# A change to a kernel

A Trainium2 kernel in raw Bass. Each change is traced through the code before it is run; then its result is given, and at the end why.

## The inputs

From the reference program:

~~~python
kernel_name = 'mk_gnn_preln_d2_gnn_r8_5d7da8'
~~~

The reference program's inputs, by name, type and shape:

~~~text
x: float32 [6250, 512]
src: int32 [100000]
dst: int32 [100000]
edge_attr_4: float32 [100000, 4]
edge_attr_8: float32 [100000, 8]
L0_gnn_W0: float32 [512, 512]
L0_gnn_b0: float32 [512]
L0_gnn_lw0: float32 [512, 512]
L0_gnn_lb0: float32 [512]
L0_gnn_g0: float32 [512]
L0_gnn_be0: float32 [512]
L0_gnn_W1: float32 [512, 512]
L0_gnn_b1: float32 [512]
L0_gnn_lw1: float32 [512, 512]
L0_gnn_lb1: float32 [512]
L0_gnn_g1: float32 [512]
L0_gnn_be1: float32 [512]
L0_gnn_pw: float32 [512, 512]
L0_gnn_pb: float32 [512]
L1_gnn_W_up0: float32 [128, 128]
L1_gnn_W_up1: float32 [128, 128]
L1_gnn_W_mlp1: float32 [8, 64]
L1_gnn_W_mlp2: float32 [64, 64]
L1_gnn_W_mlp3: float32 [64, 64]
L1_gnn_W_mlp4: float32 [64, 512]
L1_gnn_W_out0: float32 [256, 128]
L1_gnn_W_out1: float32 [256, 128]
~~~

## The kernel

This version passes the check below. Parts that the changes do not touch are left out, as marked.

~~~python
from contextlib import ExitStack
import concourse.bass as bass
from concourse import mybir
P = 128
N, D, E = 6250, 512, 100000
NW = (N + P - 1) // P
NPAD = NW * P
TAIL = N - (NW - 1) * P
NT = 784
NG = NT // 2
NB = 8
NK = 6
NV = 4
BT = 4
LAG = 1
NU = 4
KC = D // P
HID = 64
RB = 8
EPS = 1e-5
SILU_2MOM = 1.679177
AVG = 10.0
ALU = mybir.AluOpType
ACT = mybir.ActivationFunctionType
# ... lines 25 to 28 left out
X = mybir.AxisListType.X
def build(nc, a, out):
    with ExitStack() as ctx:
        def sb(name, shape, dt=F32):
            return ctx.enter_context(nc.sbuf_tensor(name, shape, dt))
        def sem(name):
            return ctx.enter_context(nc.semaphore(name))
        def dram(name, shape, dt=F32):
            return nc.dram_tensor(name, shape, dt).ap()
# ... lines 38 to 45 left out
        bank = [ctx.enter_context(nc.psum_tensor(f"bank{i}", [P, D], F32)) for i in range(8)]
        src_i = sb("src_i", [P, NT + BT], I32)
        dst_f = sb("dst_f", [P, NT])
        y_t = sb("y_t", [P, NT * 4])
# ... lines 50 to 65 left out
        W = {k: dense_w[:, i, :, :] for i, k in enumerate(("W0", "lw0", "W1", "lw1", "pw"))}
# ... lines 67 to 72 left out
        bia = {k: sb("v_" + k, [P, D]) for k in ("b1", "lb1", "g1", "be1", "pb")}
        ring = sb("ring", [P, NK * BT * D])
        ring_h = ring[:, :].bitcast(F16).rearrange("p (b k n) -> p b k n", b=NK, k=BT)
        for i, k in enumerate(("b0", "g0", "be0")):
            bia[k] = ring[:, 10752 + i * D:10752 + (i + 1) * D]
# ... lines 78 to 110 left out
        ohp_b = ohp[:, :, :, :].rearrange("p (b a) k n -> p b (a k) n", b=NV)
        ring_b = ring[:, :].bitcast(F16).rearrange("p (b k h n) -> p b k h n", b=NK, k=BT, h=2)
        idx_b = sb("idx", [P, NK, BT], I32)
        idx = idx_b[:, :, :].rearrange("p b (a k) -> p (b a) k", k=2)
        tw = sb("tw", [P, 2 * D], F16)
# ... lines 116 to 118 left out
        AT = sb("AT", [P, 8, P])
# ... lines 120 to 144 left out
        def s(name):
            return sem(name)
# ... lines 147 to 161 left out
        n_g, n_hi, n_tr, n_ht, n_mm, n_hl = (s("norm_affine_ready"), s("norm_table_high"), s("norm_turned"),
                                             s("norm_transposed"), s("norm_projected"), s("norm_loop_ready"))
        hl_st = [s(f"loop0_stored{i}") for i in range(2)]
        sq_ready, sq_sum, nrm_max, nrm_root = (s("squares_ready"), s("squares_summed"), s("column_norm_ready"),
                                               s("column_norm_root"))
        def peeled(eng, stages):
            depth = max(d for d, _ in stages)
            for w in range(depth + 1):
                for d, f in stages:
                    if w - d >= 0:
                        f(w - d)
            with eng.Fori(depth + 1, NW) as w:
                for d, f in stages:
                    f(w - d)
            for w in range(NW, NW + depth):
                for d, f in stages:
                    if w - d < NW:
                        f(w - d)
        def tiles(eng, stages):
            depth = max(d for d, _ in stages)
            first = depth + depth % 2 + 2
            def at(tile):
                for d, f in stages:
                    if 0 <= tile - d < NW:
                        f(tile - d, (tile - d) // 2, (tile - d) % 2)
            for tile in range(first):
                at(tile)
            with eng.Fori(first // 2, NW // 2) as j:
                for b in range(2):
                    for d, f in stages:
                        f(j * 2 + (b - d), j + (b - d) // 2, (b - d) % 2)
            for tile in range(NW - NW % 2, NW + depth):
                at(tile)
        def before(eng, sm, tile, back=2):
            if not isinstance(tile, int) or tile >= back:
                eng.wait_ge(sm, tile - (back - 1))
        def after(eng, sm, w, per=1):
            if isinstance(w, int):
                if w > 0:
                    eng.wait_ge(sm, w * per)
            else:
                eng.wait_ge(sm, w * per)
        def looped(eng, body, n):
            body(0)
            with eng.Fori(1, n) as i:
                body(i)
        def rows(t, w):
            return t[w * P:(w + 1) * P, :] if isinstance(w, int) else t[bass.ds(w * P, P), :]
        def col(t, w):
            return t[:, w:w + 1] if isinstance(w, int) else t[:, bass.ds(w, 1)]
        def window_range(eng, w):
            at = w * 2
            if isinstance(w, int):
                la, ha = rng[0:1, at:at + 1], rng[0:1, at + 1:at + 2]
            else:
                la, ha = rng[0:1, bass.ds(at, 1)], rng[0:1, bass.ds(w * 2 + 1, 1)]
            return eng.value_load(la, min_val=0, max_val=NG - 2), eng.value_load(ha, min_val=2, max_val=NG)
        def block_range(eng, w):
            if isinstance(w, int):
                la, ha = rngb[0:1, 0, w:w + 1], rngb[0:1, 1, w:w + 1]
            else:
                la, ha = rngb[0:1, 0, bass.ds(w, 1)], rngb[0:1, 1, bass.ds(w, 1)]
            return eng.value_load(la, min_val=0, max_val=NT // BT - 1), eng.value_load(ha, min_val=1, max_val=NT // BT)
        def pick(eng, sel, lo, hi, body):
            if hi - lo == 1:
                body(lo)
                return
            mid = (lo + hi) // 2
            with eng.If(sel < mid):
                pick(eng, sel, lo, mid, body)
            with eng.Else():
                pick(eng, sel, mid, hi, body)
        def over_windows(eng, window):
            window(0)
            window(1)
            with eng.Fori(2, NW - 1) as w:
                window(w)
            window(NW - 1)
        block = ctx.enter_context(nc.Block())
        def gcn_sems(L):
            names = ("used", "idx_ready", "onehot", "arrived", "sum_done", "self_in", "hl_in", "y_read",
                     "relu_done", "stats", "std", "scale")
            if L == 0:
                names += ("r_stored", "tab_stored", "hl_stored", "tn", "h1_ready", "turned", "at_ready", "dense_done",
                          "high", "tab_ready", "hl_ready")
            else:
                names += ("r0_in", "xs_ready", "xs_turned", "xT_ready", "proj_done", "x_in", "x1_ready", "x1_stored",
                          "h_ready", "h_turned", "hT_ready", "up_done", "up_ready", "up_stored")
            S = {k: s(f"gcn{L}_{k}") for k in names}
            S["got"] = [s(f"gcn{L}_gathered{k}") for k in range(NK)]
            return S
        G = [gcn_sems(0), gcn_sems(1)]
        w_bank = [[bank[2], bank[3]], [bank[7], bank[5]]]
        m_bank = [bank[4], bank[6]]
        M = {k: s("tp_" + k) for k in (
            "idx_ready", "w_done", "w13", "t2", "q0", "p2", "u_used", "w_read", "onehot", "seg_done",
            "sum_done", "mA", "mB", "turned", "mT_a", "mT_b", "o_done", "x1_in", "out_ready", "stored")}
        M["got"] = [s(f"tp_gathered{k}") for k in range(NU)]
        M["hid_in"] = [s(f"tp_hidden_in{k}") for k in range(2)]
        @block.sync
        def _(sp):
            for t, k in ((src_i[:, 0:NT], "src_t"), (dst_i, "dst_t"), (dst_g, "dst_g"), (y_t[:, :], "ea_t")):
                sp.dma_start(t, a[k]).then_inc(s_edge, 16)
            for k in bia:
                sp.dma_start(bia[k][:, :], a[k].rearrange("(a d) -> a d", a=1).broadcast_to([P, D])).then_inc(s_small, 16)
            sp.dma_start(wup[:, 0, :], a["W_up0"]).then_inc(s_small, 16)
            sp.dma_start(wup[:, 1, :], a["W_up1"]).then_inc(s_small, 16)
            sp.dma_start(wo[:, 0:2, :], a["W_out0"].rearrange("(c p) n -> p c n", p=P)).then_inc(s_small, 16)
            sp.dma_start(wo[:, 2:4, :], a["W_out1"].rearrange("(c p) n -> p c n", p=P)).then_inc(s_small, 16)
            sp.wait_ge(s_wz, 3)
            for t, k, n in ((w1, "W_mlp1", RB), (w2, "W_mlp2", HID), (w3, "W_mlp3", HID)):
                for h in range(2):
                    sp.dma_start(t[h * n:(h + 1) * n, h * HID:(h + 1) * HID], a[k]).then_inc(s_small, 16)
            for h in range(2):
                for c, f in enumerate((0, 2, 1, 3)):
                    sp.dma_start(w4[h * HID:(h + 1) * HID, c * P:(c + 1) * P],
                                 a["W_mlp4"][:, f * P:(f + 1) * P]).then_inc(s_small, 16)
            sp.wait_ge(s_gext, 1)
            sp.dma_start(ext_d.rearrange("a (p q) -> p a q", q=4), ext[:, :, :]).then_inc(s_extst, 16)
            for k in W:
                sp.dma_start(W[k][:, :, :], a[k].rearrange("(c p) n -> p c n", p=P)).then_inc(s_big, 16)
            sp.wait_ge(s_extst, 16)
            sp.dma_start(extb[:, :, :], ext_d.rearrange("(o a) g -> o a g", o=1).broadcast_to([NW, 2, NG])).then_inc(s_extld, 16)
            def load_x(tile, q, b):
                before(sp, n_h, tile)
                if isinstance(tile, int) and tile == NW - 1:
                    sp.dma_start(xin[0:TAIL, b, :], a["x"][N - TAIL:N, :]).then_inc(x_in[b], 16)
                else:
                    sp.dma_start(xin[:, b, :], rows(a["x"], tile)).then_inc(x_in[b], 16)
            def store_table(tile, q, b):
                sp.wait_ge(n_out, tile + 1)
                sp.dma_start(rows(tab_d[0], tile), tout[:, b, :]).then_inc(t_st[b], 16)
                sp.wait_ge(n_hl, tile + 1)
                sp.dma_start(rows(hl_d[0], tile), hl_out[b][:, :]).then_inc(hl_st[b], 16)
            sp.wait_ge(s_rcol, 1)
            sp.dma_start(rng_d, rcol_i[:, :]).then_inc(s_rst, 16)
            sp.wait_ge(s_rst, 16)
            sp.dma_start(rng[:, :], rng_d.rearrange("(o w) k -> o (w k)", o=1).broadcast_to([P, 2 * NW])).then_inc(s_rld, 16)
            tiles(sp, [(0, load_x), (8, store_table)])
            for b in range(2):
                sp.wait_ge(t_st[b], 16 * (NW // 2 + 1 - b))
                sp.wait_ge(hl_st[b], 16 * (NW // 2 + 1 - b))
            for L in range(2):
                S = G[L]
                def load_self(w, S=S, L=L):
                    after(sp, S["sum_done"], w)
                    sp.dma_start(tw[:, :], rows(tab_d[L], w)).then_inc(S["self_in"], 16)
                def load_hl(w, S=S, L=L):
                    after(sp, S["y_read"], w)
                    sp.dma_start(hlw[:, :], rows(hl_d[L], w)).then_inc(S["hl_in"], 16)
                def store_r(w, S=S):
                    sp.wait_ge(S["relu_done"], w + 1)
                    sp.dma_start(rows(r0_d, w), r[:, :]).then_inc(S["r_stored"], 16)
                def store_tab(w, S=S):
                    sp.wait_ge(S["tab_ready"], w + 1)
                    sp.dma_start(rows(tab_d[1], w), tout[:, 0, :]).then_inc(S["tab_stored"], 16)
                def store_hl(w, S=S):
                    sp.wait_ge(S["hl_ready"], w + 1)
                    sp.dma_start(rows(hl_d[1], w), agg[:, :]).then_inc(S["hl_stored"], 16)
                def load_r0(w, S=S):
                    after(sp, S["xs_ready"], w)
                    sp.dma_start(r0w[:, :], rows(r0_d, w)).then_inc(S["r0_in"], 16)
                def load_x(w, S=S):
                    after(sp, S["x1_ready"], w)
                    if isinstance(w, int) and w == NW - 1:
                        sp.dma_start(xw[0:TAIL, :], a["x"][N - TAIL:N, :]).then_inc(S["x_in"], 16)
                    else:
                        sp.dma_start(xw[:, :], rows(a["x"], w)).then_inc(S["x_in"], 16)
                def store_x1(w, S=S):
                    sp.wait_ge(S["x1_ready"], w + 1)
                    sp.dma_start(rows(x1_d, w), x1[:, :]).then_inc(S["x1_stored"], 16)
                def store_up(w, S=S):
                    sp.wait_ge(S["up_ready"], w + 1)
                    sp.dma_start(rows(up_d, w), uo[:, :]).then_inc(S["up_stored"], 16)
# ... lines 336 to 346 left out
            sp.reg_mov(c, 1)
            def hidden(w):
                lo, hi = window_range(sp, w)
                with sp.Fori(lo, hi) as g:
                    n = sp.snap(c)
                    def load(b):
                        sp.wait_ge(M["w_done"], n)
                        sp.reg_add(c, c, 1)
                        sp.dma_start(hid[:, b, :], hid_d[bass.ds(g, 1), :, :].rearrange("g p e -> p (g e)")).then_inc(
                            M["hid_in"][b], 16)
                    pick(sp, sp.snap(n % 2), 0, 2, load)
            def load_x1(w):
                after(sp, M["out_ready"], w)
                sp.dma_start(xw[:, :], rows(x1_d, w)).then_inc(M["x1_in"], 16)
            def store_out(w):
                sp.wait_ge(M["out_ready"], w + 1)
                if isinstance(w, int) and w == NW - 1:
                    sp.dma_start(out[N - TAIL:N, :], x1[0:TAIL, :]).then_inc(M["stored"], 16)
                else:
                    sp.dma_start(rows(out, w), x1[:, :]).then_inc(M["stored"], 16)
            peeled(sp, [(0, hidden), (2, store_out), (1, load_x1)])
            sp.wait_ge(M["stored"], 16 * NW)
        @block.gpsimd
        def _(g_):
            g_.iota(iota_i[:, :], [[1, P]], base=0, channel_multiplier=0).then_inc(s_cst, 1)
            g_.iota(pid_i[:, :], [[1, 1]], base=0, channel_multiplier=1).then_inc(s_cst, 1)
            g_.iota(asc_i[:, :], [[1, NG]], base=1, channel_multiplier=0).then_inc(s_cst, 1)
            g_.iota(wlo_i[:, :], [[1, 1]], base=0, channel_multiplier=P).then_inc(s_cst, 1)
            g_.memset(eps[:, :], EPS).then_inc(s_cst, 1)
            g_.memset(zeros[:, :], 0.0).then_inc(s_cst, 1)
            g_.memset(src_i[:, NT:], 0).then_inc(s_cst, 1)
            g_.memset(ones, 1.0).then_inc(s_cst, 1)
            g_.memset(w1[:, :], 0.0).then_inc(s_wz, 1)
            g_.memset(w2[:, :], 0.0).then_inc(s_wz, 1)
            g_.memset(w3[:, :], 0.0).then_inc(s_wz, 1)
            def affine(tile, q, b):
                g_.wait_ge(n_t, tile + 1)
                g_.tensor_tensor(tn[:, b, :], tn[:, b, :], bia["g0"][:, :], ALU.mult)
                g_.drain()
                before(g_, n_tr, tile)
                g_.tensor_tensor(t32[:, b, :], tn[:, b, :], bia["be0"][:, :], ALU.add).then_inc(n_g, 1)
            tiles(g_, [(0, affine)])
            def gathers(S, table, name, buffers, ring_v, idx_t):
                c = g_.alloc_register(f"pool_{name}_count")
                g_.reg_mov(c, 1)
                def body(w):
                    lo, hi = window_range(g_, w)
                    with g_.Fori(lo, hi) as g:
                        n = g_.snap(c)
                        g_.wait_ge(S["u_used"], n)
                        def gather(b):
                            g_.tensor_copy(idx_t[:, b, :], src_i[:, bass.ds(g * 2, 2)]).then_inc(S["idx_ready"], 1)
                            g_.wait_ge(S["idx_ready"], c)
                            g_.reg_add(c, c, 1)
                            for k in range(2):
                                g_.indirect_dma_start(ring_v[:, b, k, :], None, table,
                                                      bass.IndirectOffsetOnAxis(idx_t[:, b, k:k + 1], 0)).then_inc(S["got"][b], 16)
                        pick(g_, g_.snap(n % buffers), 0, buffers, gather)
                peeled(g_, [(0, body)])
            def gathers_ahead(S, table, name):
                c = g_.alloc_register(f"pool_{name}_count")
                g_.reg_mov(c, 1)
                d = g_.alloc_register(f"pool_{name}_copied")
                g_.reg_mov(d, 0)
                free = [g_.alloc_register(f"pool_{name}_free{b}") for b in range(NK)]
                for b in range(NK):
                    g_.reg_mov(free[b], NV)
                def body(w):
                    lo, hi = block_range(g_, w)
                    n = g_.snap(c)
                    slot, first = g_.snap(n % NK), g_.snap(lo * BT)
                    if not isinstance(w, int) or w > 0:
                        last = g_.snap(d)
                        g_.wait_ge(S["idx_ready"], last)
                    g_.reg_add(d, d, 1)
                    g_.tensor_copy(idx_b[:, bass.ds(slot, 1), :].rearrange("p b k -> p (b k)"),
                                   src_i[:, bass.ds(first, BT)]).then_inc(S["idx_ready"], 1)
                    with g_.Fori(lo, hi) as g:
                        n = g_.snap(c)
                        copied, ahead = g_.snap(d), g_.snap(g * BT + BT)
                        landed = g_.snap((n + (NK - 1 - LAG)) // NK * (16 * BT))
                        visited = g_.snap(n + w + (NV + 1))
                        def gather(b):
                            def row(k):
                                g_.indirect_dma_start(ring_h[:, b, k, :], None, table,
                                                      bass.IndirectOffsetOnAxis(idx_b[:, b, k:k + 1], 0)).then_inc(S["got"][b], 16)
                            g_.wait_ge(S["used"], free[b])
                            g_.reg_mov(free[b], visited)
                            g_.wait_ge(S["idx_ready"], copied)
                            g_.reg_add(d, d, 1)
                            row(0)
                            row(1)
                            g_.tensor_copy(idx_b[:, (b + 1) % NK, :], src_i[:, bass.ds(ahead, BT)]).then_inc(S["idx_ready"], 1)
                            row(2)
                            with g_.If(n > LAG):
                                g_.wait_ge(S["got"][(b - LAG) % NK], landed)
                                g_.nop().then_inc(S["arrived"], 1)
                            row(3)
                            g_.reg_add(c, c, 1)
                        pick(g_, g_.snap(n % NK), 0, NK, gather)
                peeled(g_, [(0, body)])
                total = g_.snap(c)
                for b in range(NK):
                    g_.wait_ge(S["got"][b], g_.snap((total + (NK - 2 - (b - 1) % NK)) // NK * (16 * BT)))
                g_.nop().then_inc(S["arrived"], LAG)
                last = g_.snap(d)
                g_.wait_ge(S["idx_ready"], last)
                g_.nop().then_inc(S["idx_ready"], 1)
            g_.wait_ge(s_edge, 64)
            g_.wait_ge(s_blocks, 1)
            for b in range(2):
                g_.wait_ge(t_st[b], 16 * (NW // 2 + 1 - b))
                g_.wait_ge(hl_st[b], 16 * (NW // 2 + 1 - b))
            gathers_ahead(G[0], tab_d[0], "gcn0")
            g_.wait_ge(G[0]["tab_stored"], 16 * NW)
            gathers_ahead(G[1], tab_d[1], "gcn1")
            g_.wait_ge(G[1]["up_stored"], 16 * NW)
            gathers(M, up_d, "tp", NU, ring_u, idx)
        @block.scalar
        def _(ac):
            ac.wait_ge(s_small, 16 * (len(bia) + 4 + 6 + 8))
            ac.mul(w1[:, :], w1[:, :], RB ** -0.5)
            for t in (w2, w3):
                ac.mul(t[:, :], t[:, :], SILU_2MOM * HID ** -0.5)
            ac.mul(w4[:, 0:3 * P], w4[:, 0:3 * P], SILU_2MOM * HID ** -0.5)
            ac.mul(w4[:, 3 * P:], w4[:, 3 * P:], SILU_2MOM * HID ** -0.5 * 3 ** -0.5)
            ac.mul(wup[:, :, :], wup[:, :, :], P ** -0.5)
            ac.mul(wo[:, :, :], wo[:, :, :], (2 * P) ** -0.5 / AVG)
            ac.drain()
            ac.nop().then_inc(s_wsc, 1)
            ac.wait_ge(s_big, 16 * len(W))
            for L, k in enumerate(("W0", "W1")):
                if L > 0:
                    ac.wait_ge(sq_sum, L)
                ac.activation(wsq[:, :, :], W[k][:, :, :], ACT.Square).then_inc(sq_ready, 1)
            ac.wait_ge(nrm_max, 1)
            ac.activation(bound[:, :, 7], bound[:, :, 7], ACT.Sqrt).then_inc(nrm_root, 1)
            ac.wait_ge(deg_ready, 1)
            ac.activation(rdeg[:, :], rdeg[:, :], ACT.Sqrt).then_inc(deg_sq, 1)
            def std1(tile, q, b):
                ac.wait_ge(n_st1, tile + 1)
                ac.activation(mv[:, b, 2:3], mv[:, b, 1:2], ACT.Sqrt, bias=eps[:, 0:1]).then_inc(n_sd1, 1)
            def relu1(tile, q, b):
                ac.wait_ge(n_rs1, tile + 1)
                before(ac, n_t, tile)
                ac.activation(hrel[:, b, :], xin[:, b, :], ACT.Relu, bias=mv[:, b, 4:5], scale=mv[:, b, 3:4]).then_inc(n_h, 1)
            def std2(tile, q, b):
                ac.wait_ge(n_st2, tile + 1)
                ac.activation(mv2[:, b, 2:3], mv2[:, b, 1:2], ACT.Sqrt, bias=eps[:, 0:1]).then_inc(n_sd2, 1)
            def scaled1(tile, q, b):
                ac.wait_ge(n_rs2, tile + 1)
                before(ac, n_g, tile)
                ac.activation(tn[:, b, :], hrel[:, b, :], ACT.Identity, bias=mv2[:, b, 4:5],
                              scale=mv2[:, b, 3:4]).then_inc(n_t, 1)
            def copy_turned(tile, q, b):
                ac.wait_ge(n_tr, tile + 1)
                before(ac, n_mm, tile)
                ac.copy(AT[:, b * 4:b * 4 + 4, :], bank[b][:, :].rearrange("p (c n) -> p c n", c=4)).then_inc(n_ht, 1)
            def table_high(tile, q, b):
                ac.wait_ge(n_mm, tile + 1)
                after(ac, t_st[b], q, 16)
                ac.mul(tout[:, b, 0:D], bank[2 + b][:, :], col(dup[:, 0, :], tile)).then_inc(n_hi, 1)
            tiles(ac, [(3, scaled1), (7, table_high), (5, copy_turned), (1, relu1), (2, std2), (0, std1)])
            ac.wait_ge(s_blocks, 1)
            for L in range(2):
                S = G[L]
                def relu_r(w, S=S, L=L):
                    ac.wait_ge(S["y_read"], w + 1)
                    if L == 0:
                        after(ac, S["r_stored"], w, 16)
                    else:
                        after(ac, S["xs_ready"], w)
                    ac.activation(r[:, :], yb[:, :], ACT.Relu).then_inc(S["relu_done"], 1)
                def std(w, S=S):
                    ac.wait_ge(S["stats"], w + 1)
                    ac.activation(mv[:, 0, 2:3], mv[:, 0, 1:2], ACT.Sqrt, bias=eps[:, 0:1]).then_inc(S["std"], 1)
                def scaled(w, S=S):
                    ac.wait_ge(S["scale"], w + 1)
                    after(ac, S["h1_ready"], w)
                    ac.activation(tn[:, 0, :], r[:, :], ACT.Identity, bias=mv[:, 0, 4:5],
                                  scale=mv[:, 0, 3:4]).then_inc(S["tn"], 1)
                def copy_at(w, S=S):
                    ac.wait_ge(S["turned"], w + 1)
                    after(ac, S["dense_done"], w)
                    ac.copy(AT[:, 0:4, :], bank[1][:, :].rearrange("p (c n) -> p c n", c=4)).then_inc(S["at_ready"], 1)
                def high(w, S=S):
                    ac.wait_ge(S["dense_done"], w + 1)
                    after(ac, S["tab_stored"], w, 16)
                    ac.mul(tout[:, 0, 0:D], bank[2][:, :], col(dup[:, 1, :], w)).then_inc(S["high"], 1)
                def copy_xT(w, S=S):
                    ac.wait_ge(S["xs_turned"], w + 1)
                    after(ac, S["proj_done"], w)
                    ac.copy(xT[:, :, :], bank[1][:, :].rearrange("p (c n) -> p c n", c=4)).then_inc(S["xT_ready"], 1)
                def relu_h(w, S=S):
                    ac.wait_ge(S["scale"], w + 1)
                    after(ac, S["h_turned"], w)
                    ac.activation(hrel[:, 0, :], x1[:, :], ACT.Relu, bias=mv[:, 0, 4:5],
                                  scale=mv[:, 0, 3:4]).then_inc(S["h_ready"], 1)
                def copy_hT(w, S=S):
                    ac.wait_ge(S["h_turned"], w + 1)
                    after(ac, S["up_done"], w)
                    ac.copy(hT[:, :, :], bank[3][:, :].rearrange("p (c n) -> p c n", c=4)).then_inc(S["hT_ready"], 1)
                def up_out(w, S=S):
                    ac.wait_ge(S["up_done"], w + 1)
                    after(ac, S["up_stored"], w, 16)
                    ac.copy(uo[:, :], bank[7][:, :]).then_inc(S["up_ready"], 1)
                def act1(i):
                    ac.wait_ge(m1, i + 1)
                    if not isinstance(i, int) or i > 0:
                        ac.wait_ge(m2, i)
                    ac.activation(hA[:, 0, :], bank[4][:, :], ACT.Silu).then_inc(a1, 1)
                def act2(i):
                    ac.wait_ge(m2, i + 1)
                    if not isinstance(i, int) or i > 0:
                        ac.wait_ge(m3, i)
                    ac.activation(hB[:, 0, :], bank[5][:, :], ACT.Silu).then_inc(a2, 1)
                def act3(i):
                    ac.wait_ge(m3, i + 1)
                    to = hC[:, i % 2, :] if isinstance(i, int) else hC[:, bass.ds(i % 2, 1), :].rearrange("p b n -> p (b n)")
                    ac.activation(to, bank[6][:, :], ACT.Silu).then_inc(a3, 1)
                def load_ef(i):
                    if not isinstance(i, int) or i > 1:
                        ac.wait_ge(ef_in, i * 16)
                        ac.wait_ge(m1, i - 1)
                    to = ef[:, i % 2, :] if isinstance(i, int) else ef[:, bass.ds(i % 2, 1), :].rearrange("p b n -> p (b n)")
                    ac.dma_start(to, a["ef_t"][:, bass.ds(i * D, D)]).then_inc(ef_in, 16)
                def store_hid(i):
                    ac.wait_ge(a3, i + 1)
                    if not isinstance(i, int) or i > 0:
                        ac.wait_ge(hid_out, i * 16)
                    of = hC[:, i % 2, :] if isinstance(i, int) else hC[:, bass.ds(i % 2, 1), :].rearrange("p b n -> p (b n)")
                    ac.dma_start(hid_d[bass.ds(i * 4, 4), :, :].rearrange("g p e -> p g e"),
                                 of.rearrange("p (g e) -> p g e", g=4)).then_inc(hid_out, 16)
                if L == 1:
                    c = ac.alloc_register("act_radial_count")
                    ac.reg_mov(c, 1)
                    def radial(w, c=c):
                        lo, hi = block_range(ac, w)
                        with ac.Fori(lo, hi) as g:
                            n = ac.snap(c)
                            with ac.If(n < NG // 4 - 3):
                                act3(n)
                                act2(n + 1)
                                act1(n + 2)
                                store_hid(n)
                                load_ef(n + 3)
                            ac.reg_add(c, c, 1)
# ... lines 594 to 620 left out
            ac.wait_ge(hid_out, 16 * (NG // 4))
            ac.nop().then_inc(M["w13"], 1)
            ac.nop().then_inc(M["p2"], 1)
            lo_r, hi_r = ac.alloc_register("act_tp_lo"), ac.alloc_register("act_tp_hi")
            def weigh(g):
                n = ac.snap(c)
                def pair(u):
# ... lines 628 to 630 left out
                    ac.drain()
                    ac.wait_ge(M["got"][u], ac.snap((n + (NU - 1)) // NU * 32))
                    for k in range(2):
                        ins = ac.mul(q0[:, b, k, :], ring_u[:, u, k, P:2 * P], yg[:, b, 4 * k + 1:4 * k + 2])
# ... lines 635 to 647 left out
                    ac.reg_add(c, c, 1)
                pick(ac, ac.snap(n % NU), 0, NU, pair)
            def first_pair(w):
                lo, hi = window_range(ac, w)
                ac.reg_mov(lo_r, lo)
                ac.reg_mov(hi_r, hi)
                weigh(lo)
            def rest(w):
                with ac.Fori(ac.snap(lo_r) + 1, ac.snap(hi_r)) as g:
                    weigh(g)
            def keep_a(w):
                ac.wait_ge(M["sum_done"], w + 1)
                after(ac, M["turned"], w)
                ac.copy(mA[:, :], bank[0][:, :]).then_inc(M["mA"], 1)
            def copy_mT(w):
                ac.wait_ge(M["turned"], w + 1)
                after(ac, M["o_done"], w)
                ac.copy(mT[:, 0:4, :], bank[4][:, :].rearrange("p (c n) -> p c n", c=4)).then_inc(M["mT_a"], 1)
            def window(w):
                rest(w)
                if not isinstance(w, int) or w < NW - 1:
                    first_pair(w + 1)
                keep_a(w)
                copy_mT(w)
# ... lines 672 to 674 left out
        def _(ve):
# ... lines 676 to 682 left out
            ve.drain()
            ve.nop().then_inc(s_gext, 1)
            ve.tensor_copy(hi_f[:, :], hi_i[:, :])
            ve.tensor_copy(lo_f[:, :], lo_i[:, :])
# ... lines 687 to 699 left out
            def degree_onehots(j):
                for b in range(2):
                    if not isinstance(j, int):
                        ve.wait_ge(oh_used, j * 2 - 1 + b)
                    at = bass.ds((j * 2 + b) * 8, 8)
                    ve.tensor_tensor(ohl[:, b, :, :], iota_t[:, :, :], lo_f[:, at].unsqueeze(1).broadcast_to([P, P, 8]),
                                     ALU.is_equal)
                    ve.tensor_tensor(ohh[:, b, :, :], iota_t[:, 0:NW, :], hi_f[:, at].unsqueeze(1).broadcast_to([P, NW, 8]),
                                     ALU.is_equal).then_inc(oh_rdy, 1)
# ... lines 709 to 732 left out
            ve.drain()
            ve.nop().then_inc(nrm_max, 1)
            for L in range(2):
                for i, k in enumerate((f"g{L}", f"be{L}")):
# ... lines 737 to 767 left out
            ve.drain()
            ve.nop().then_inc(deg_ready, 1)
            def stats(src, b, s_t=st, m_t=mv):
                ve.bn_stats(s_t[:, b, :], src)
                ve.drain()
                return ve.bn_aggr(m_t[:, b, 0:2], s_t[:, b, :])
            def scale(b, m_t=mv):
                ve.reciprocal(m_t[:, b, 3:4], m_t[:, b, 2:3])
                ve.drain()
                return ve.scalar_tensor_tensor(out=m_t[:, b, 4:5], in0=m_t[:, b, 0:1], scalar=-1.0, in1=m_t[:, b, 3:4],
                                               op0=ALU.mult, op1=ALU.mult)
            def stats1(tile, q, b):
                ve.wait_ge(x_in[b], (q + 1) * 16)
                before(ve, n_h, tile)
                stats(xin[:, b, :], b).then_inc(n_st1, 1)
            def scale1(tile, q, b):
                ve.wait_ge(n_sd1, tile + 1)
                scale(b).then_inc(n_rs1, 1)
            def stats2(tile, q, b):
                ve.wait_ge(n_h, tile + 1)
                before(ve, n_t, tile)
                stats(hrel[:, b, :], b, st2, mv2).then_inc(n_st2, 1)
            def scale2(tile, q, b):
                ve.wait_ge(n_sd2, tile + 1)
                scale(b, mv2).then_inc(n_rs2, 1)
            def table_low(tile, q, b):
                ve.wait_ge(n_hi, tile + 1)
                ve.scalar_tensor_tensor(out=tout[:, b, D:], in0=bank[2 + b][:, :], scalar=col(dup[:, 0, :], tile),
                                        in1=tout[:, b, 0:D], op0=ALU.mult, op1=ALU.subtract).then_inc(n_out, 1)
                after(ve, hl_st[b], q, 16)
                ve.tensor_tensor(hl_out[b][:, :], bank[4 + b][:, :], bia["b0"][:, :], ALU.add).then_inc(n_hl, 1)
# ... lines 799 to 819 left out
            ve.drain()
            ve.nop().then_inc(s_blocks, 1)
            for L in range(2):
                S = G[L]
# ... lines 824 to 826 left out
                def onehots(w, S=S, c=c, end=end):
                    lo, hi = block_range(ve, w)
                    def onehot(ids, g, v):
                        ve.tensor_tensor(ohp_b[:, bass.ds(v % NV, 1), :, :].rearrange("p b k e -> p (b k) e"),
                                         ids.unsqueeze(1).broadcast_to([P, BT, P]),
                                         dst_f[:, bass.ds(g * BT, BT)].unsqueeze(2).broadcast_to([P, BT, P]),
                                         ALU.is_equal).then_inc(S["onehot"], 1)
                        ve.reg_add(c, c, 1)
                    ve.drain()
                    if not isinstance(w, int) or w > 0:
                        last, v = ve.snap(end), ve.snap(c)
                        ve.tensor_scalar(iota_s[:, :], iota_w[:, :], col(apart, w), None, ALU.add)
                        ve.drain()
                        ve.wait_ge(S["used"], v)
                        onehot(iota_s[:, :], last, v)
                    ve.reg_mov(end, hi - 1)
                    with ve.Fori(lo, hi) as g:
                        v = ve.snap(c)
                        ve.wait_ge(S["used"], v)
                        onehot(iota_w[:, :], g, v)
                    ve.drain()
                    ve.tensor_scalar(iota_w[:, :], iota_w[:, :], float(P), None, ALU.add)
                def layer_out(w, S=S, L=L):
                    ve.wait_ge(S["sum_done"], w + 1)
                    ve.wait_ge(S["hl_in"], (w + 1) * 16)
                    after(ve, S["relu_done"], w)
                    ve.scalar_tensor_tensor(out=yb[:, :], in0=bank[0][:, :], scalar=col(dse[:, L, :], w), in1=hlw[:, :],
                                            op0=ALU.mult, op1=ALU.add).then_inc(S["y_read"], 1)
                def second_norm(w, S=S):
                    ve.wait_ge(S["relu_done"], w + 1)
                    stats(r[:, :], 0).then_inc(S["stats"], 1)
                    ve.wait_ge(S["std"], w + 1)
                    scale(0).then_inc(S["scale"], 1)
                    ve.wait_ge(S["tn"], w + 1)
                    after(ve, S["turned"], w)
                    ve.tensor_tensor(t32[:, 0, :], tn[:, 0, :], bia["g1"][:, :], ALU.mult)
                    ve.drain()
                    ve.tensor_tensor(t32[:, 0, :], t32[:, 0, :], bia["be1"][:, :], ALU.add).then_inc(S["h1_ready"], 1)
                def low(w, S=S):
                    ve.wait_ge(S["high"], w + 1)
                    ve.scalar_tensor_tensor(out=tout[:, 0, D:], in0=bank[2][:, :], scalar=col(dup[:, 1, :], w),
                                            in1=tout[:, 0, 0:D], op0=ALU.mult, op1=ALU.subtract).then_inc(S["tab_ready"], 1)
                    after(ve, S["hl_stored"], w, 16)
                    ve.tensor_tensor(agg[:, :], bank[3][:, :], bia["b1"][:, :], ALU.add).then_inc(S["hl_ready"], 1)
                def project_in(w, S=S):
                    ve.wait_ge(S["relu_done"], w + 1)
                    ve.wait_ge(S["r0_in"], (w + 1) * 16)
                    after(ve, S["xs_turned"], w)
                    ve.tensor_tensor(xs[:, :], r[:, :], r0w[:, :], ALU.add).then_inc(S["xs_ready"], 1)
# ... lines 876 to 894 left out
            ve.wait_ge(G[1]["up_ready"], NW)
            ve.nop().then_inc(M["u_used"], NU)
            ve.nop().then_inc(M["w_read"], 1)
            ve.tensor_copy(iota_w[:, :], iota[:, :])
            lo_r, hi_r = ve.alloc_register("dve_tp_lo"), ve.alloc_register("dve_tp_hi")
            def messages(g):
                n = ve.snap(c)
                def pair(ub):
# ... lines 903 to 932 left out
                    ve.reg_add(c, c, 1)
                pick(ve, ve.snap(n % NU), 0, NU, pair)
            def first_pair(w):
                lo, hi = window_range(ve, w)
                ve.reg_mov(lo_r, lo)
                ve.reg_mov(hi_r, hi)
                messages(lo)
            def rest(w):
                with ve.Fori(ve.snap(lo_r) + 1, ve.snap(hi_r)) as g:
                    messages(g)
                ve.drain()
                ve.tensor_scalar(iota_w[:, :], iota_w[:, :], float(P), None, ALU.add)
                ve.drain()
            def keep_b(w):
                ve.wait_ge(M["sum_done"], w + 1)
                after(ve, M["turned"], w)
                ve.tensor_copy(mB[:, :], bank[1][:, :]).then_inc(M["mB"], 1)
            def copy_mT(w):
                ve.wait_ge(M["turned"], w + 1)
                after(ve, M["o_done"], w)
                ve.tensor_copy(mT[:, 4:8, :], m_bank[1][:, :].rearrange("p (c n) -> p c n", c=4)).then_inc(M["mT_b"], 1)
            def finish(w):
                ve.wait_ge(M["x1_in"], (w + 1) * 16)
                ve.wait_ge(M["o_done"], w + 1)
                after(ve, M["stored"], w, 16)
                ve.tensor_tensor(x1[:, 0:P], xw[:, 0:P], bank[6][:, 0:P], ALU.add)
                ve.tensor_tensor(x1[:, P:].rearrange("p (v m) -> p v m", m=3), xw[:, P:].rearrange("p (v m) -> p v m", m=3),
                                 bank[6][:, P:].rearrange("p (m v) -> p v m", m=3), ALU.add).then_inc(M["out_ready"], 1)
            def window(w):
                rest(w)
                if not isinstance(w, int) or w > 0:
                    finish(w - 1)
                if not isinstance(w, int) or w < NW - 1:
                    first_pair(w + 1)
                keep_b(w)
                copy_mT(w)
# ... lines 969 to 973 left out
        def _(pe):
            pe.wait_ge(s_wsc, 1)
            def touch(t, n, start):
                return pe.matmul(t, zeros[:, 0:P], zeros[:, 0:n], start=start, stop=not start, skip_group_check=True)
            def degrees(j, b):
                pe.wait_ge(oh_rdy, j * 2 + 1 + b)
                for t in range(8):
                    ins = pe.matmul(bank[6][:, 0:NW], ohl[:, b, :, t], ohh[:, b, :, t], start=False, stop=False,
                                    skip_group_check=True)
                ins.then_inc(oh_used, 1)
            def histogram(j):
                degrees(j, 0)
                degrees(j, 1)
            touch(bank[6][:, 0:NW], NW, True)
            looped(pe, histogram, NT // 16)
            touch(bank[6][:, 0:NW], NW, False).then_inc(deg_sum, 1)
            for L in range(2):
                pe.wait_ge(sq_ready, L + 1)
                for i in range(KC):
                    ins = pe.matmul(bank[7 - 2 * L][:, :], ones, wsq[:, i, :], start=(i == 0), stop=(i == KC - 1))
                ins.then_inc(sq_sum, 1)
            pe.wait_ge(deg_ready, 1)
            def turn_tile(tile, q, b):
                pe.wait_ge(n_g, tile + 1)
                before(pe, n_ht, tile)
                for i in range(4):
                    ins = pe.transpose(bank[b][:, i * P:(i + 1) * P], t32[:, b, i * P:(i + 1) * P], ident[:, :])
                ins.then_inc(n_tr, 1)
            def project_tile(tile, q, b):
                pe.wait_ge(n_ht, tile + 1)
                before(pe, n_out, tile)
                before(pe, n_hl, tile)
                for i in range(4):
                    pe.matmul(bank[2 + b][:, :], AT[:, b * 4 + i, :], W["W0"][:, i, :], start=(i == 0), stop=(i == 3))
                for i in range(4):
                    ins = pe.matmul(bank[4 + b][:, :], AT[:, b * 4 + i, :], W["lw0"][:, i, :], start=(i == 0),
                                    stop=(i == 3))
                ins.then_inc(n_mm, 1)
            tiles(pe, [(0, turn_tile), (1, project_tile)])
            pe.wait_ge(n_hl, NW)
            pe.wait_ge(s_blocks, 1)
            for L in range(2):
                S = G[L]
                c = pe.alloc_register(f"pe_gcn{L}_count")
                pe.reg_mov(c, 1)
                v_r = pe.alloc_register(f"pe_gcn{L}_visits")
                pe.reg_mov(v_r, 1)
                pe.nop().then_inc(S["used"], NV)
                def layer1(i):
                    pe.wait_ge(ef_in, (max(i, 1) + 1) * 16 if isinstance(i, int) else i * 16 + 16)
                    if not isinstance(i, int) or i > 0:
                        pe.wait_ge(a1, i)
                    at = ef[:, i % 2, :] if isinstance(i, int) else ef[:, bass.ds(i % 2, 1), :].rearrange("p b n -> p (b n)")
                    pe.matmul(bank[4][:, :], w1[:, :], at, start=True, stop=True).then_inc(m1, 1)
                def layer2(i):
                    pe.wait_ge(a1, i + 1)
                    if not isinstance(i, int) or i > 0:
                        pe.wait_ge(a2, i)
                    pe.matmul(bank[5][:, :], w2[:, :], hA[:, 0, :], start=True, stop=True).then_inc(m2, 1)
                def layer3(i):
                    pe.wait_ge(a2, i + 1)
                    if not isinstance(i, int) or i > 0:
                        pe.wait_ge(a3, i)
                    pe.matmul(bank[6][:, :], w3[:, :], hB[:, 0, :], start=True, stop=True).then_inc(m3, 1)
                def edge_sum(w, S=S, L=L, c=c, v_r=v_r):
                    lo, hi = block_range(pe, w)
                    after(pe, S["y_read"], w)
                    def visit(slot, at, first):
                        for k in range(BT):
                            for h in range(2):
                                ins = pe.matmul(bank[0][:, :],
                                                ohp_b[:, bass.ds(at, 1), k, :].rearrange("p b n -> p (b n)"),
                                                ring_b[:, bass.ds(slot, 1), k, h, :].rearrange("p b n -> p (b n)"),
                                                start=(first and k == 0 and h == 0), stop=False, skip_group_check=True)
                        ins.then_inc(S["used"], 1)
                        pe.reg_add(v_r, v_r, 1)
                    if not isinstance(w, int) or w > 0:
                        v, n = pe.snap(v_r), pe.snap(c)
                        slot, at = pe.snap((n - 1) % NK), pe.snap(v % NV)
                        pe.wait_ge(S["onehot"], v)
                        visit(slot, at, True)
                    else:
                        touch(bank[0][:, :], D, True)
                    with pe.Fori(lo, hi) as g:
                        v, n = pe.snap(v_r), pe.snap(c)
                        slot, at = pe.snap(n % NK), pe.snap(v % NV)
                        pe.wait_ge(S["arrived"], n)
                        pe.wait_ge(S["onehot"], v)
                        visit(slot, at, False)
                        if L == 1:
                            with pe.If(n < NG // 4 - 3):
                                layer3(n)
                                layer2(n + 1)
                                layer1(n + 2)
                        pe.reg_add(c, c, 1)
                    pe.wait_ge(S["self_in"], (w + 1) * 16)
                    pe.matmul(bank[0][:, :], ident_h[:, :], tw[:, 0:D], start=False, stop=False, skip_group_check=True)
                    pe.matmul(bank[0][:, :], ident_h[:, :], tw[:, D:], start=False, stop=True,
                              skip_group_check=True).then_inc(S["sum_done"], 1)
                def turn(w, S=S):
                    pe.wait_ge(S["h1_ready"], w + 1)
                    after(pe, S["at_ready"], w)
                    for i in range(4):
                        ins = pe.transpose(bank[1][:, i * P:(i + 1) * P], t32[:, 0, i * P:(i + 1) * P], ident[:, :])
                    ins.then_inc(S["turned"], 1)
                def dense(w, S=S):
                    pe.wait_ge(S["at_ready"], w + 1)
                    after(pe, S["tab_ready"], w)
                    after(pe, S["hl_ready"], w)
                    for i in range(4):
                        pe.matmul(bank[2][:, :], AT[:, i, :], W["W1"][:, i, :], start=(i == 0), stop=(i == 3))
                    for i in range(4):
                        ins = pe.matmul(bank[3][:, :], AT[:, i, :], W["lw1"][:, i, :], start=(i == 0), stop=(i == 3))
                    ins.then_inc(S["dense_done"], 1)
                def turn_xs(w, S=S):
                    pe.wait_ge(S["xs_ready"], w + 1)
                    after(pe, S["xT_ready"], w)
                    for i in range(4):
                        ins = pe.transpose(bank[1][:, i * P:(i + 1) * P], xs[:, i * P:(i + 1) * P], ident[:, :])
                    ins.then_inc(S["xs_turned"], 1)
                def project(w, S=S):
                    pe.wait_ge(S["xT_ready"], w + 1)
                    after(pe, S["x1_ready"], w)
                    for i in range(4):
                        ins = pe.matmul(bank[2][:, :], xT[:, i, :], W["pw"][:, i, :], start=(i == 0), stop=(i == 3))
                    ins.then_inc(S["proj_done"], 1)
                def turn_h(w, S=S):
                    pe.wait_ge(S["h_ready"], w + 1)
                    after(pe, S["hT_ready"], w)
                    for i in range(4):
                        sr = hrel[:, 0, 0:P] if i == 0 else hrel[:, 0, P:].rearrange("p (u m) -> p m u", m=3)[:, i - 1, :]
                        ins = pe.transpose(bank[3][:, i * P:(i + 1) * P], sr, ident[:, :])
                    ins.then_inc(S["h_turned"], 1)
                def up(w, S=S):
                    pe.wait_ge(S["hT_ready"], w + 1)
                    after(pe, S["up_ready"], w)
                    for i in range(4):
                        ins = pe.matmul(bank[7][:, i * P:(i + 1) * P], hT[:, i, :], wup[:, min(i, 1), :], start=True, stop=True)
                    ins.then_inc(S["up_done"], 1)
                if L == 0:
                    peeled(pe, [(2, turn), (0, edge_sum), (2, dense), (3, lambda w: None)])
                else:
                    layer1(0)
                    layer2(0)
                    layer1(1)
                    layer3(0)
                    layer2(1)
                    layer1(2)
                    peeled(pe, [(2, turn_xs), (4, turn_h), (0, edge_sum), (2, project), (4, up)])
                    last = NG // 4 - 1
                    layer3(last - 2)
                    layer2(last - 1)
                    layer1(last)
                    layer3(last - 1)
                    layer2(last)
                    layer3(last)
                    pe.wait_ge(a3, NG // 4)
            c = pe.alloc_register("pe_tp_count")
            pe.reg_mov(c, 1)
            pe.wait_ge(G[1]["up_ready"], NW)
            pe.wait_ge(G[1]["y_read"], NW)
            pe.wait_ge(G[1]["x1_ready"], NW)
            pe.nop().then_inc(M["w_done"], 2)
            pe.nop().then_inc(M["seg_done"], 2)
            def edge_weights(n, b):
                pe.wait_ge(M["hid_in"][b], 16 if isinstance(n, int) else pe.snap((n + 1) // 2 * 16))
                pe.wait_ge(M["w_read"], n)
                pe.wait_ge(M["w13"], n)
                for h in range(2):
                    for k in range(2):
                        ins = pe.matmul(w_bank[k][h][:, 0:2 * P], hid[k * HID:(k + 1) * HID, b, :],
                                        w4[k * HID:(k + 1) * HID, h * 2 * P:(h + 1) * 2 * P], start=True, stop=True)
                ins.then_inc(M["w_done"], 1)
            def sum_pair(n, b):
                pe.wait_ge(M["u_used"], n + NU)
                pe.wait_ge(M["p2"], n + 1)
                for k in range(2):
                    for h in range(2):
                        ins = pe.matmul(bank[h][:, :], oh[:, b, k, :], msg[:, b, k, h, :], start=False, stop=False,
                                        skip_group_check=True)
                ins.then_inc(M["seg_done"], 1)
            def turn_m(w):
                pe.wait_ge(M["mA"], w + 1)
                pe.wait_ge(M["mB"], w + 1)
                after(pe, M["mT_a"], w)
                after(pe, M["mT_b"], w)
                after(pe, M["out_ready"], w)
                for i in range(8):
                    sr = (mA if i < 4 else mB)[:, (i % 4) * P:(i % 4 + 1) * P]
                    ins = pe.transpose(m_bank[i // 4][:, (i % 4) * P:(i % 4 + 1) * P], sr, ident[:, :])
                ins.then_inc(M["turned"], 1)
            def out_product(w):
                pe.wait_ge(M["mT_a"], w + 1)
                pe.wait_ge(M["mT_b"], w + 1)
                after(pe, M["out_ready"], w)
                for i in range(4):
                    first, second = (0, 4) if i == 0 else (4 + i, i)
                    o = bank[6][:, i * P:(i + 1) * P]
                    pe.matmul(o, mT[:, first, :], wo[:, 0 if i == 0 else 2, :], start=True, stop=False)
                    ins = pe.matmul(o, mT[:, second, :], wo[:, 1 if i == 0 else 3, :], start=False, stop=True)
                ins.then_inc(M["o_done"], 1)
            def weights_ahead():
                n = pe.snap(c)
                def step(b):
                    edge_weights(n, b)
                    sum_pair(n - 1, 1 - b)
                pick(pe, pe.snap(n % 2), 0, 2, step)
                pe.reg_add(c, c, 1)
            def window(w):
                lo, hi = window_range(pe, w)
                after(pe, M["mA"], w)
                after(pe, M["mB"], w)
                touch(bank[0][:, :], D, True)
                touch(bank[1][:, :], D, True)
                if not isinstance(w, int) or w > 0:
                    turn_m(w - 1)
                with pe.Fori(lo + 1, hi) as g:
                    weights_ahead()
                if not isinstance(w, int) or w > 0:
                    out_product(w - 1)
                if not isinstance(w, int) or w < NW - 1:
                    weights_ahead()
                else:
                    n = pe.snap(c)
                    pick(pe, pe.snap(n % 2), 0, 2, lambda b: sum_pair(n - 1, 1 - b))
                touch(bank[0][:, :], D, False)
                touch(bank[1][:, :], D, False).then_inc(M["sum_done"], 1)
            edge_weights(1, 1)
            pe.reg_add(c, c, 1)
# ... lines 1203 to 1205 left out
_SHORT = {"W0": "L0_gnn_W0", "b0": "L0_gnn_b0", "lb0": "L0_gnn_lb0", "g0": "L0_gnn_g0", "be0": "L0_gnn_be0",
# ... lines 1207 to 1210 left out
def kernel(**inputs):
# ... lines 1212 to 1229 left out
    for name, v in laid.items():
        v = _np.ascontiguousarray(v)
        arrays[f"in_{name}_dram"] = v
        args[name] = nc.dram_tensor(f"in_{name}_dram", v.shape, _mybir.dt.from_np(v.dtype), kind="ExternalInput").ap()
    out = nc.dram_tensor("out_0_dram", (N, D), _mybir.dt.float32, kind="ExternalOutput").ap()
# ... lines 1235 to 1238 left out
~~~

## The check

Each version is built for the chip and then run in the instruction-level simulator with its race detector on. The run must end, and the outputs must be finite and agree with the reference within bounds. A version can fail by a data race, a semaphore race, a deadlock, NaN or inf, wrong values, a read of memory that it has not written, or a refusal by the build. The simulator fills memory that was never written with NaN and refuses most reads of bytes that still belong to an earlier tile.

## Change 1, to the kernel above

~~~diff
--- before.py
+++ after.py
@@ -239,7 +239,7 @@
             window(NW - 1)
         block = ctx.enter_context(nc.Block())
         def gcn_sems(L):
-            names = ("used", "idx_ready", "onehot", "arrived", "sum_done", "self_in", "hl_in", "y_read",
+            names = ("used", "idx_ready", "onehot", "sum_done", "self_in", "hl_in", "y_read",
                      "relu_done", "stats", "std", "scale")
             if L == 0:
                 names += ("r_stored", "tab_stored", "hl_stored", "tn", "h1_ready", "turned", "at_ready", "dense_done",
@@ -424,7 +424,6 @@
                     with g_.Fori(lo, hi) as g:
                         n = g_.snap(c)
                         copied, ahead = g_.snap(d), g_.snap(g * BT + BT)
-                        landed = g_.snap((n + (NK - 1 - LAG)) // NK * (16 * BT))
                         visited = g_.snap(n + w + (NV + 1))
                         def gather(b):
                             def row(k):
@@ -438,17 +437,10 @@
                             row(1)
                             g_.tensor_copy(idx_b[:, (b + 1) % NK, :], src_i[:, bass.ds(ahead, BT)]).then_inc(S["idx_ready"], 1)
                             row(2)
-                            with g_.If(n > LAG):
-                                g_.wait_ge(S["got"][(b - LAG) % NK], landed)
-                                g_.nop().then_inc(S["arrived"], 1)
                             row(3)
                             g_.reg_add(c, c, 1)
                         pick(g_, g_.snap(n % NK), 0, NK, gather)
                 peeled(g_, [(0, body)])
-                total = g_.snap(c)
-                for b in range(NK):
-                    g_.wait_ge(S["got"][b], g_.snap((total + (NK - 2 - (b - 1) % NK)) // NK * (16 * BT)))
-                g_.nop().then_inc(S["arrived"], LAG)
                 last = g_.snap(d)
                 g_.wait_ge(S["idx_ready"], last)
                 g_.nop().then_inc(S["idx_ready"], 1)
@@ -1057,7 +1049,8 @@
                     with pe.Fori(lo, hi) as g:
                         v, n = pe.snap(v_r), pe.snap(c)
                         slot, at = pe.snap(n % NK), pe.snap(v % NV)
-                        pe.wait_ge(S["arrived"], n)
+                        landed = pe.snap((n + (NK - 1)) // NK * (16 * BT))
+                        pick(pe, pe.snap(n % NK), 0, NK, lambda b: pe.wait_ge(S["got"][b], landed))
                         pe.wait_ge(S["onehot"], v)
                         visit(slot, at, False)
                         if L == 1:
~~~

### Trace

1. The diff, hunk by hunk.
- Hunk 1: the name "arrived" leaves `gcn_sems`; `S["arrived"]` no longer exists.
- Hunk 2: Pool's `landed` value is removed from `gathers_ahead`.
- Hunk 3a: the in-loop block `If(n > LAG)` goes, with its wait on `S["got"][(b - LAG) % NK]` and its increment of "arrived".
- Hunk 3b: the tail goes: `total`, six Pool waits on `S["got"][b]`, and the last "arrived" increment.
- Hunk 4: in `edge_sum`, PE's wait on "arrived" becomes a `pick` over six branches, each `pe.wait_ge(S["got"][b], landed)` with `landed = (n + 5) // 6 * 64`. It touches `got[0..5]`, the `ring` slots read by `visit`, and PE registers.

2. Remaining uses of "arrived". The printed uses were the two Pool increments and the PE wait, and all three are removed. Left-out lines such as 336 to 346, 594 to 620 and 824 to 826 cannot be checked; the printed code has no dangling name.

3. The new count on PE. Both `c` registers start at 1 and step once per block over the same `block_range`. Block n goes to slot n % 6, and each `gather(b)` issues four `row(k)` DMAs at +16, so 64 per block.
- n=1: slot 1, landed 6//6·64 = 64, first use.
- n=6: slot 0, 11//6·64 = 64, first use.
- n=7: slot 1, 12//6·64 = 128, second use.
- n=100: slot 4, 105//6 = 17, giving 1088; the blocks 4, 10, …, 100 number 17.
- Last block T: ceil(T/6)·64, which the last gather into that slot reaches.

The value agrees with the number of gathers per slot on every trip.

4. Can a later block's increments meet the wait for block n? The Trainium skill, "DMA: Bandwidth & Descriptors", warns that two DMAs in flight on one semaphore can fill each other's count. The next increments of `got[b]` come from block n+6, behind `g_.wait_ge(S["used"], free[b])`. At block n, `free[b]` is set to `visited = n + w + 5`. "used" starts at NV = 4 and gains 1 per visit. Visit numbers: window 0 has v = n, and each later window adds one leading revisit, so block n in window w is visit n + w. After it, used = 4 + n + w; after the following visit, used = n + w + 5. So block n+6 is issued only after the visit following block n's visit has completed. For n=1, w=0: free[1] = 6, reached after visit 2, and PE passed `got[1] >= 64` before visit 1. The threshold is the full 64 of four DMAs, with nothing else in flight on that semaphore. PE's wait is met by one set of increments only.

5. Ring reads. The visit of block n reads `ring_b` slot n % 6 after the wait of step 3, which is a direct DMA-to-PE order. The leading revisit reads slot `(n - 1) % NK`, already waited on when block n−1 was visited; its overwrite by block n+5 needs used ≥ `visited` of block n−1, which is exactly that revisit's increment. Ring data stays ordered both ways.

6. What else did the removed Pool waits order? The indirect DMAs also read `idx_b[:, b, k:k + 1]`, and Pool rewrites these slots: `g_.tensor_copy(idx_b[:, (b + 1) % NK, :], src_i[:, bass.ds(ahead, BT)])`. At block n this overwrites slot (n+1) % 6, last read by the gathers of block n−5. Before the change, block n−1 had waited for block n−2's DMAs, and earlier blocks for earlier ones, so block n−5 was known complete. Is it still ordered?
- n=5: copy into slot 0, which no DMA has read yet in layer 0.
- n=6: copy into slot 1, read by block 1's four DMAs. Pool's waits before it: `used >= free[0]`, with free[0] = NV = 4, met by PE's initial `nop().then_inc(S["used"], NV)`; and `idx_ready >= copied`, which covers only Pool's own copies. No printed wait ties this copy to the completion of block 1's DMAs. PE's wait on `got[1]` reaches Pool only through a "used" value of 5 or more, and Pool has not waited for one by block 6.

7. Does queue order close it? The skill's DMA page says the completion semaphore is the ordering a kernel author has; when the index operand is consumed, the Trainium skill does not say. Issue of block 1's DMAs ahead of the copy on the same queue therefore gives no claimable order. The write to `idx_b` slot 1 at n=6 and block 1's reads of it are unordered, provided block 6 exists; with 196 blocks of edges it does. If window 0 ends before block 6, the result is the same, since free[0] is 4 regardless of w.

8. Steady state. At block n ≥ 7, Pool waits used ≥ (n−6) + w' + 5, the visit after block n−6's visit. Within a window that is block n−5's visit, which followed PE's wait on its `got`; the copy into slot (n+1) % 6 is then ordered. Example n=7: free[1] = 6, visit 2 done, block 2 complete, copy into slot 2 safe. When block n−6 ends a window, the following visit is the revisit of n−6, and block n−5's DMAs are again not covered. The window-start copy into slot n % 6 repeats the same slot as the previous block's ahead copy and shares its exposure. The fault recurs at such boundaries.

9. The removed tail. Pool no longer waits for layer 0's last gathers, but `g_.wait_ge(G[0]["tab_stored"], 16 * NW)` follows the last `sum_done` through y_read, dense and the store, so layer 1's first copies are ordered after all layer-0 gathers, each of which PE waited on. `G[1]["up_stored"]` does the same for `gathers(M, …)`.

10. Deadlock and build. Pool's block n needs the visit after n−6, PE's visit n needs block n, so the chain advances. A branch holding only a wait is a sequencer instruction; register use on PE grows by `landed` and one `n % NK` per traced copy, and no printed line gives a limit to add against.

11. Weighing. PE's new wait has the right value and a single source (steps 3 and 4), and ring data is ordered. The removed Pool waits also protected `idx_b`, and at n=6 of layer 0 the copy into slot 1 has no order with block 1's index reads on any schedule. A pass needs the detector to count the index read as finished at issue. A build refusal over registers is a lesser possibility. The forecast is a data race on `idx_b`.

Verdict before the run: it fails with a data race (chance of passing: 22 in 100).

### Result

The version failed with a data race.

~~~text
RaceCondition: Single-core race (core 0)
WRITE(idx) without proper synchronization with prior op READ(idx) that updates gcn0_gathered1 to 16, but this WRITE only waited on gcn0_gathered1 >= 0.
Prior Instruction I-825 :  PL DMACopy out=[dt.float16@ring_set+4096:[[24576, 128], [1, 1024]]] in=[dt.float16@tab0_d_set:[[1024, 6272], [1, 1024]], dt.int32@idx_set+4:[[24, 128], [1, 1]], R[Pool_last_index_823]] queue=qPoolDynamic mode=Copy oob_is_err=True cce_op=AluOpType.bypass single_packet=False ant_dge_precooked=False  update:S[gcn0_gathered1]+=16
Current Instruction I-798 :  PL TensorCopy out=[dt.int32@idx_set+4:[[24, 128], [1, 4]]] in=[dt.int32@src_i_set:R[Pool_tmp_805][[788, 128], [1, 4]]]  update:S[gcn0_idx_ready]++1
~~~

## Trying a fix

Steps 6 to 8 found this fault. The write I-798 is the ahead copy into slot 1 at n=6. The read I-825 is block 1's row 0 gather, whose completion takes gcn0_gathered1 to 16; Pool had waited for 0. Block n must wait for n // 6 * 64 on the target slot's semaphore, which also covers the window-start copy.

~~~diff
--- before.py
+++ after.py
@@ -425,4 +425,5 @@
                         n = g_.snap(c)
                         copied, ahead = g_.snap(d), g_.snap(g * BT + BT)
+                        released = g_.snap(n // NK * (16 * BT))
                         visited = g_.snap(n + w + (NV + 1))
                         def gather(b):
@@ -436,4 +437,5 @@
                             row(0)
                             row(1)
+                            g_.wait_ge(S["got"][(b + 1) % NK], released)
                             g_.tensor_copy(idx_b[:, (b + 1) % NK, :], src_i[:, bass.ds(ahead, BT)]).then_inc(S["idx_ready"], 1)
                             row(2)
~~~

At n=6 the copy waits for 64 on got[1], at n=11 for 64 on got[0], at n=12 for 128 on got[1]: all earlier gathers of that slot. Those are already issued, so no deadlock follows. The next increments come from block n+1, issued after this wait. The window-start copy follows the preceding block's wait. PE still waits on got directly. One Pool register value returns; the main risk is a race hidden behind the first. Chance of passing: 88 in 100.

The patched version passed the check.

The run confirms that the per-slot wait closes the race on `idx_b` and that no deadlock or second race shows in the simulator; the patched version was not run on a chip. The patch cures the fault. PE still waits on `got` directly, without the relay, but Pool again waits for gathers of five blocks earlier before each ahead copy from n=6, so `row(2)` and `row(3)` can be held behind them. No other printed place needs mending.

## Why change 1 failed

The message reports a write to a DMA's index operand that is not ordered after the DMA's read of it. Such a write must be ordered after that DMA's completion, for example by a wait on its semaphore on the writing engine or by a chain of waits that passes through such a wait on another engine, as `used` gives within a window in step 8. The Trainium skill, "DMA: Bandwidth & Descriptors", likewise names the completion semaphore as the author's ordering. In the passing kernel the copy was protected by `g_.wait_ge(S["got"][(b - LAG) % NK], landed)`: block 2 waited for block 1's 64. Harm on a chip is unsettled (not run).

The trace in hindsight. Step 6 decided it, and it holds. The result settles step 11's doubt: the detector does not count the index read as finished at issue. The build accepted the `pick` of waits (step 10's open point), and no left-out line broke the build over "arrived" (step 2, which rested on left-out lines). Step 7's 196 is NT // BT; the block ranges are left out. Step 8's window-boundary race was not run separately; the patched version lacks it, since its wait precedes every ahead copy and has a count above 0 from n=6, and the window-start copy follows block n−1's wait on the same slot.

To carry over. When a wait on an indirect DMA's completion semaphore moves from the issuing engine to the consumer, check that every rewrite of the DMA's index buffer, on whichever engine, is still ordered after the DMA's completion. Trace the first wrap of the ring, where slot-free thresholds still hold their initial values.
